# A change to a kernel

A Trainium2 kernel in raw Bass. Each change is traced through the code before it is run; then its result is given, and at the end why.

## The inputs

The reference program's inputs, by name, type and shape:

~~~text
dense_ctx: float32 [512, 16]
ids: int32 [512, 32]
tbl_0: float32 [125000, 128]
tbl_1: float32 [1250, 128]
tbl_2: float32 [1000, 128]
tbl_3: float32 [1250, 128]
tbl_4: float32 [12500, 128]
tbl_5: float32 [12500, 128]
tbl_6: float32 [1000, 128]
tbl_7: float32 [1000, 128]
tbl_8: float32 [12500, 128]
tbl_9: float32 [1000, 128]
tbl_10: float32 [1000, 128]
tbl_11: float32 [1250, 128]
tbl_12: float32 [1000, 128]
tbl_13: float32 [12500, 128]
tbl_14: float32 [1000, 128]
tbl_15: float32 [1000, 128]
tbl_16: float32 [1000, 128]
tbl_17: float32 [12500, 128]
tbl_18: float32 [1000, 128]
tbl_19: float32 [12500, 128]
tbl_20: float32 [12500, 128]
tbl_21: float32 [1250, 128]
tbl_22: float32 [12500, 128]
tbl_23: float32 [1250, 128]
tbl_24: float32 [1000, 128]
tbl_25: float32 [1000, 128]
tbl_26: float32 [1000, 128]
tbl_27: float32 [1250, 128]
tbl_28: float32 [1250, 128]
tbl_29: float32 [1000, 128]
tbl_30: float32 [1250, 128]
tbl_31: float32 [1250, 128]
W_top1: float32 [512, 512]
b_top1: float32 [512]
W_top2: float32 [512, 256]
b_top2: float32 [256]
W_top3: float32 [256, 1]
~~~

## The kernel

This version passes the check below. Lines that stand in the diff are not repeated here, as marked.

~~~python
from contextlib import ExitStack
import numpy as np
import concourse.bass as bass
from concourse import mybir
F32 = mybir.dt.float32
F32R = mybir.dt.float32r
F16 = mybir.dt.float16
I32 = mybir.dt.int32
U32 = mybir.dt.uint32
ALU = mybir.AluOpType
ACT = mybir.ActivationFunctionType
P = 128
FEATS = 32
HOT = 10
COLD = FEATS - HOT
DIM = 128
HOT_CHUNKS = 8
HOT_BUFS = 2
QUAD = 32
NQ = P // QUAD
BANK = 512
# ... lines 22 to 28 stand in the diff
UNIT = 2 * BLOCK
# ... lines 30 to 49 stand in the diff
            return ctx.enter_context(nc.sbuf_tensor(name, shape, dt))
        def psum(name, shape):
# ... lines 52 to 59 stand in the diff
        identity = sb("identity", [P, P])
# ... lines 61 to 68 stand in the diff
        high = [sb(f"high{i}", [P, HOT_CHUNKS, DIM], F32R) for i in range(HOT_BUFS)]
        low = [sb(f"low{i}", [P, HOT_CHUNKS, DIM], F32R) for i in range(HOT_BUFS)]
        one_hot = [sb(f"one_hot{i}", [P, HOT_CHUNKS, n_batch], F32R) for i in range(HOT_BUFS)]
        hot_t = sb("hot_t", [P, HOT, n_batch])
        emb_t = [sb(f"emb_t{i}", [P, BLOCK, FEATS]) for i in range(2)]
# ... lines 74 to 99 stand in the diff
        one_hot_ready = sem("one_hot_ready")
        high_ready = sem("high_ready")
        low_ready = sem("low_ready")
        hot_done = sem("hot_done")
# ... lines 104 to 109 stand in the diff
        dense_cleared = sem("dense_cleared")
        rows_known = sem("rows_known")
        idx_ready = sem("idx_ready")
        gather_waits = sem("gather_waits")
        gathered = [sem(f"gathered{i}") for i in range(BLOCKS * SETS)]
        transposed = sem("transposed")
        copied = [sem("even_copied"), sem("odd_copied")]
        hot_placed = sem("hot_placed")
        gram_ready = sem("gram_ready")
        pairs_low = sem("pairs_low")
        pairs_high = sem("pairs_high")
        h1_done = sem("h1_done")
        h1_ready = sem("h1_ready")
        h2_done = sem("h2_done")
        h2_ready = sem("h2_ready")
        y_done = sem("y_done")
        y_ready = sem("y_ready")
        stored = sem("stored")
# ... lines 128 to 135 stand in the diff
            def load_table(i, w):
                sp.dma_start(hot_table(i), hot_tables[bass.ds(i, 1), :, :, :].rearrange("i p c d -> (i p) c d")
                             ).then_inc(table_in[w], 16)
            for w in range(HOT_BUFS):
                load_ids(w, w)
                load_table(w, w)
            with sp.Fori(1, hot_turns) as j:
                for w in range(HOT_BUFS):
                    sp.wait_ge(table_in[w], j * 16)
                    load_table(j * HOT_BUFS + w, w)
                    sp.wait_ge(ids_16_ready, j * HOT_BUFS + (w + 1 - HOT_BUFS))
                    load_ids(j * HOT_BUFS + w, w)
            sp.dma_start(w1_sb[:], w1.rearrange("p (c n) -> p c n", c=CHUNKS)).then_inc(weights_in, 16)
            sp.dma_start(w2_sb[:], w2.rearrange("(k p) n -> p k n", p=P)).then_inc(weights_in, 16)
            sp.wait_ge(y_ready, n_batch // UNIT)
            sp.dma_start(out.rearrange("b o -> o b"), y[:]).then_inc(stored, 16)
            sp.wait_ge(stored, 16)
        @block.gpsimd
        def _(pool):
            nc.gpsimd.memset(identity[:], 0.0).then_inc(zeroed, 1)
            pool.wait_ge(zeroed, 1)
            nc.gpsimd.affine_select(out=identity[:], in_=identity[:], compare_op=ALU.not_equal, fill=1.0, base=0,
                                    pattern=[[-1, P]], channel_multiplier=1).then_inc(identity_ready, 1)
            def wait(signal, value):
                pool.wait_ge(signal, value)
                pool.sem_inc(gather_waits, 1)
            def gather_turn(t, first):
                for u in range(BLOCKS):
                    wait(idx_ready, t * BLOCKS + (u + 1))
                    for n in range(SETS):
                        if not first:
                            wait(transposed, t * (BLOCKS * SETS) + ((u - BLOCKS) * SETS + n + 1))
                        for k in range(SET_AT[n], SET_AT[n + 1]):
                            pool.indirect_dma_start(
                                rows[:, u * GATHERS + k, :], None, table,
                                bass.IndirectOffsetOnAxis(row_idx[:, u, k:k + 1].bitcast(U32), 0),
                            ).then_inc(gathered[u * SETS + n], 16)
# ... lines 173 to 210 stand in the diff
                    k = w
# ... lines 212 to 257 stand in the diff
                nc.scalar.copy(hot_id_16[:, i, :].rearrange("p h b -> p (h b)"), hot_id[w][:]).then_inc(ids_16_ready, 1)
            def round_high(j, w):
                act.wait_ge(hot_banks, j * HOT_BUFS + (w + 1))
                act.wait_ge(table_in[w], j * 16 + 16)
                act.wait_ge(ids_16_ready, j * HOT_BUFS + (w + 1))
                nc.scalar.copy(high[w][:], hot_table(j * HOT_BUFS + w)).then_inc(high_ready, 1)
# ... lines 264 to 299 stand in the diff
                    last = nc.scalar.activation(dst[:, m, :], src[:, m, :], ACT.Relu, bias=bias[:, m:m + 1])
                last.then_inc(ready, 1)
            def hidden1(t, v):
                hidden(h1, h1_ps, b1_sb, M1, t, v, h1_done, h1_ready)
            def hidden2(t, v):
                hidden(h2, h2_ps, b2_sb, M2, t, v, h2_done, h2_ready)
            def result(t, v):
                act.wait_ge(y_done, t * UNITS + (v + 1))
                nc.scalar.copy(y[:, bass.ds(t * TURN + v * UNIT, UNIT)], y_ps).then_inc(y_ready, 1)
# ... lines 309 to 392 stand in the diff
                    for k in range(M1):
                        last = nc.tensor.matmul(h2_ps[:, m, :], w2_sb[:, k, m * P:(m + 1) * P], h1[:, k, :],
                                                start=(k == 0), stop=(k == M1 - 1))
                last.then_inc(h2_done, 1)
            def layer3(t, v):
                pe.wait_ge(h2_ready, t * UNITS + (v + 1))
                for k in range(M2):
                    last = nc.tensor.matmul(y_ps, w3_sb[:, k:k + 1], h2[:, k, :],
                                            start=(k == 0), stop=(k == M2 - 1))
                last.then_inc(y_done, 1)
# ... lines 403 to 436 stand in the diff
    a = {name: np.asarray(value) for name, value in inputs.items()}
    tables = [a[f"tbl_{f}"] for f in range(FEATS)]
    n_batch = a["ids"].shape[0]
    blocks = n_batch // BLOCK
    small = [f for f in range(FEATS) if tables[f].shape[0] <= 1000]
    hot = small[-HOT:]
    cold = [f for f in range(FEATS) if f not in hot]
    slots = np.array(hot + cold)
    first_row = np.cumsum([0] + [tables[f].shape[0] for f in cold[:-1]]).astype(np.int32)
    by_gather = (PER_GATHER, BLOCK, blocks, GATHERS)
    ids = a["ids"][:, cold].reshape(blocks, BLOCK, GATHERS, PER_GATHER).transpose(3, 1, 0, 2)
    first = np.broadcast_to(first_row.reshape(GATHERS, PER_GATHER).T[:, None, None, :], by_gather)
    hot_tables = np.zeros((HOT, HOT_CHUNKS * P, DIM), tables[0].dtype)
    for n, f in enumerate(hot):
        hot_tables[n, :tables[f].shape[0]] = tables[f]
    w1 = a["W_top1"]
    i, j = np.triu_indices(FEATS, k=1)
    n_pairs = len(i)
    row_of = np.zeros((FEATS, FEATS), np.int64)
    row_of[i, j] = row_of[j, i] = np.arange(n_pairs)
# ... lines 457 to 476 stand in the diff
            for name, v in arrays.items()]
    out = nc.dram_tensor("out_dram", (n_batch, 1), F32, kind="ExternalOutput").ap()
    build_tower(nc, *args, out)
    result = run_bass_kernel_spmd(nc, [arrays], core_ids=[0])
    return result.results[0]["out_dram"]
~~~

## The check

Each version is built for the chip and then run in the instruction-level simulator with its race detector on. The run must end, and the outputs must be finite and agree with the reference within bounds. A version can fail by a data race, a semaphore race, a deadlock, NaN or inf, wrong values, a read of memory that it has not written, or a refusal by the build. The simulator fills memory that was never written with NaN and refuses most reads of bytes that still belong to an earlier tile.

## Change 1, to the kernel above

~~~diff
--- before.py
+++ after.py
@@ -22,7 +22,7 @@
 BLOCK = NQ * BANK // FEATS
 PER_GATHER = P // BLOCK
 GATHERS = COLD // PER_GATHER
-SET_SIZES = [3, 2, 4, 2]
+SET_SIZES = [3, 3, 3, 2]
 SETS = len(SET_SIZES)
 SET_AT = [sum(SET_SIZES[:n]) for n in range(SETS + 1)]
 CHUNKS = FEATS // NQ
@@ -30,20 +30,16 @@
 BLOCKS = 4
 TURN = BLOCKS * BLOCK
 UNITS = TURN // UNIT
+WARM_UP = 16
 assert UNITS == 2
-EARLY_SETS = 2
-EARLY_COLS = HOT + SET_AT[EARLY_SETS] * PER_GATHER
-EARLY = (0, EARLY_COLS // NQ)
-LATE = (EARLY_COLS // NQ, CHUNKS)
-ALL = (0, CHUNKS)
-assert SET_AT[SETS] == GATHERS and max(SET_SIZES) * P <= BANK and SETS % 2 == 0 and EARLY_COLS % NQ == 0
-def build_tower(nc, table, ids, first_rows, hot_tables, hot_ids, row_numbers, minus_last_row, dense, w1, b1, w2, b2, w3, out):
+assert SET_AT[SETS] == GATHERS and max(SET_SIZES) * P <= BANK and SETS % 2 == 0
+def build_tower(nc, table, ids_firsts, hot_tables, hot_ids, row_numbers, dense, w1, w2, biases_w3, out):
     n_batch = out.shape[0]
     n_dense = dense.shape[0]
     n_h1, n_h2 = w2.shape
     M1, M2 = n_h1 // P, n_h2 // P
     turns = n_batch // TURN
-    n_gathers = ids.shape[1]
+    n_gathers = ids_firsts.shape[1] // 2
     hot_turns = HOT // HOT_BUFS
     with ExitStack() as ctx:
         def sb(name, shape, dt=F32):
@@ -52,8 +48,7 @@
             return ctx.enter_context(nc.psum_tensor(name, shape, F32))
         def sem(name):
             return ctx.enter_context(nc.semaphore(name))
-        ids_sb = sb("ids_sb", [P, n_gathers], I32)
-        first_sb = sb("first_sb", [P, n_gathers], I32)
+        ids_firsts_sb = sb("ids_firsts_sb", [P, 2, n_gathers], I32)
         all_rows = sb("all_rows", [P, n_gathers], I32)
         row_idx = sb("row_idx", [P, BLOCKS, GATHERS], I32)
         rows = sb("rows", [P, BLOCKS * GATHERS, DIM])
@@ -61,8 +56,7 @@
         zero = sb("zero", [P, 1])
         unused = sb("unused", [P, 1])
         distance = sb("distance", [P, n_batch])
-        numbers_sb = sb("numbers_sb", [P, HOT_CHUNKS])
-        minus_last_sb = sb("minus_last_sb", [P, 1])
+        numbers_sb = sb("numbers_sb", [P, HOT_CHUNKS + 1])
         hot_id = [sb(f"hot_id{w}", [P, n_batch], I32) for w in range(HOT_BUFS)]
         hot_id_16 = sb("hot_id_16", [P, HOT, n_batch], F16)
         whole = sb("whole", [P, HOT, HOT_CHUNKS, DIM])
@@ -74,26 +68,29 @@
         pairs = sb("pairs", [P, CHUNKS, n_batch])
         w1_sb = sb("w1_sb", [P, CHUNKS, n_h1])
         w2_sb = sb("w2_sb", [P, M1, n_h2])
-        w3_sb = sb("w3_sb", [P, M2])
-        b1_sb = sb("b1_sb", [P, M1])
-        b2_sb = sb("b2_sb", [P, M2])
+        biases_w3_sb = sb("biases_w3_sb", [P, M1 + 2 * M2])
+        b1_sb = biases_w3_sb[:, 0:M1]
+        b2_sb = biases_w3_sb[:, M1:M1 + M2]
+        w3_sb = biases_w3_sb[:, M1 + M2:]
         h1 = sb("h1", [P, M1, UNIT])
         h2 = sb("h2", [P, M2, UNIT])
         y = sb("y", [1, n_batch])
         turned = [psum(f"turned{n}", [P, BANK // BLOCK, BLOCK]) for n in range(SETS)]
-        hot_ps = [turned[SETS - 1 - w][:].rearrange("p f s -> p (f s)") for w in range(HOT_BUFS)]
         gram = [psum(f"gram{i}", [P, BLOCK // NQ, FEATS]) for i in range(2)]
         h1_ps = psum("h1_ps", [P, M1, UNIT])
-        h2y_ps = psum("h2y_ps", [P, M2 + 1, UNIT])
+        h2y_ps = psum("h2y_ps", [P, BANK // UNIT, UNIT])
         h2_ps = h2y_ps[:, 0:M2, :]
         y_ps = h2y_ps[0:1, M2, :]
+        hot_ps = [bank[:].rearrange("p m s -> p (m s)") for bank in (h1_ps, h2y_ps)]
+        last_h1_ps = [turned[m][:, 0:UNIT // BLOCK, :].rearrange("p f s -> p (f s)") for m in range(M1)]
+        last_h2_ps = [h2y_ps[:, 0, :], h1_ps[:, 0, :]]
         def hot_table(i):
             return whole[:, bass.ds(i, 1), :, :].rearrange("p i c d -> p (i c) d")
         ids_in = sem("ids_in")
         numbers_in = sem("numbers_in")
         dense_in = sem("dense_in")
         weights_in = sem("weights_in")
-        n_weights = 5
+        n_weights = 3
         table_in = [sem(f"table_in{w}") for w in range(HOT_BUFS)]
         hot_id_in = [sem(f"hot_id_in{w}") for w in range(HOT_BUFS)]
         ids_16_ready = sem("ids_16_ready")
@@ -104,6 +101,10 @@
         hot_banks = sem("hot_banks")
         zeroed = sem("zeroed")
         zero_ready = sem("zero_ready")
+        last_h1_done = sem("last_h1_done")
+        last_h1_ready = sem("last_h1_ready")
+        last_h2_done = sem("last_h2_done")
+        last_h2_ready = sem("last_h2_ready")
         distance_ready = sem("distance_ready")
         last_chunk_ready = sem("last_chunk_ready")
         identity_ready = sem("identity_ready")
@@ -128,8 +129,6 @@
         block = ctx.enter_context(nc.Block())
         @block.sync
         def _(sp):
-            sp.dma_start(ids_sb[:], ids).then_inc(ids_in, 16)
-            sp.dma_start(first_sb[:], first_rows).then_inc(ids_in, 16)
             def load_ids(i, w):
                 sp.dma_start(hot_id[w][:], hot_ids[bass.ds(i, 1), :].broadcast_to([P, n_batch])
                              ).then_inc(hot_id_in[w], 16)
@@ -173,38 +172,38 @@
             gather_turn(0, True)
             with pool.Fori(1, turns) as t:
                 gather_turn(t, False)
-        def copy_sets(eng, copy, parity, t, u, sets=range(SETS)):
+        def copy_sets(eng, copy, parities, t, u, sets=range(SETS)):
             for n in sets:
-                if n % 2 != parity:
+                if n % 2 not in parities:
                     continue
                 eng.wait_ge(transposed, t * (BLOCKS * SETS) + (u * SETS + n + 1))
                 first, end = HOT + SET_AT[n] * PER_GATHER, HOT + SET_AT[n + 1] * PER_GATHER
                 copy(emb_t[u % 2][:, :, first:end].rearrange("p s f -> p f s"),
-                     turned[n][:, 0:end - first, :]).then_inc(copied[parity], 1)
-        def move_pairs(eng, copy, samples, t, u, done, chunks):
-            eng.wait_ge(gram_ready, t * BLOCKS + (u + (2 if chunks == LATE else 1)))
+                     turned[n][:, 0:end - first, :]).then_inc(copied[n % 2], 1)
+        def move_pairs(eng, copy, samples, t, u, done):
+            eng.wait_ge(gram_ready, t * BLOCKS + (u + 1))
             start = t * TURN + u * BLOCK
             for s in samples:
                 for q in range(NQ):
-                    c0 = 1 if q == 0 and chunks[0] == 0 else chunks[0]
+                    c0 = 1 if q == 0 else 0
                     src = gram[u % 2][s * QUAD:(s + 1) * QUAD, :, :].rearrange("p g (c q) -> p c g q", q=NQ)
-                    dst = pairs[q * QUAD:(q + 1) * QUAD, c0:chunks[1], bass.ds(start, BLOCK)]
+                    dst = pairs[q * QUAD:(q + 1) * QUAD, c0:CHUNKS, bass.ds(start, BLOCK)]
                     dst = dst.rearrange("p c (g s) -> p c g s", s=NQ)
-                    last = copy(dst[:, :, :, s], src[:, c0:chunks[1], :, q])
+                    last = copy(dst[:, :, :, s], src[:, c0:CHUNKS, :, q])
             last.then_inc(done, 1)
         @block.vector
         def _(dve):
             nc.vector.memset(zero[:], 0.0).then_inc(zero_ready, 1)
             nc.vector.memset(pairs[0:QUAD, 0, :], 0.0).then_inc(dense_cleared, 1)
-            dve.wait_ge(ids_in, 32)
-            nc.vector.tensor_tensor(all_rows[:], ids_sb[:], first_sb[:], ALU.add).then_inc(rows_known, 1)
+            dve.wait_ge(ids_in, 16)
+            nc.vector.tensor_tensor(all_rows[:], ids_firsts_sb[:, 0, :], ids_firsts_sb[:, 1, :], ALU.add).then_inc(rows_known, 1)
             dve.wait_ge(rows_known, 1)
             def number_rows(t, u):
                 nc.vector.tensor_copy(row_idx[:, u, :], all_rows[:, bass.ds(t * (BLOCKS * GATHERS) + u * GATHERS, GATHERS)]
                                       ).then_inc(idx_ready, 1)
             for u in range(BLOCKS):
                 number_rows(0, u)
-            dve.wait_ge(numbers_in, 32)
+            dve.wait_ge(numbers_in, 16)
             with dve.Fori(0, hot_turns) as j:
                 for w in range(HOT_BUFS):
                     i = j * HOT_BUFS + w
@@ -212,46 +211,40 @@
                     dve.wait_ge(hot_banks, i + 1)
                     dve.wait_ge(ids_16_ready, i + 1)
                     for c in range(HOT_CHUNKS - 1):
-                        last = nc.vector.tensor_scalar(
+                        nc.vector.tensor_scalar(
                             one_hot[k][:, c, :], hot_id_16[:, bass.ds(i, 1), :].rearrange("p h b -> p (h b)"),
-                            numbers_sb[:, c:c + 1], None, ALU.is_equal)
-                    last.then_inc(one_hot_ready, 1)
+                            numbers_sb[:, c:c + 1], None, ALU.is_equal).then_inc(one_hot_ready, 1)
                     dve.wait_ge(high_ready, i + 1)
                     nc.vector.tensor_tensor(low[k][:], hot_table(i), high[k][:].bitcast(F32), ALU.subtract
                                             ).then_inc(low_ready, 1)
-            def copy_block(t, u, sets=range(SETS)):
-                copy_sets(dve, nc.vector.tensor_copy, 0, t, u, sets)
-            def move_block(t, u, chunks=ALL):
-                move_pairs(dve, nc.vector.tensor_copy, range(NQ // 2, NQ), t, u, pairs_high, chunks)
+            def copy_block(t, u):
+                copy_sets(dve, nc.vector.tensor_copy, (0,), t, u)
+            def move_block(t, u):
+                move_pairs(dve, nc.vector.tensor_copy, range(NQ // 2, NQ), t, u, pairs_high)
+            def number_next(t, u):
+                dve.wait_ge(transposed, t * (BLOCKS * SETS) + (u + 1) * SETS)
+                number_rows(t + 1, u)
             def turn(t, last):
+                if not last:
+                    number_next(t, 0)
+                    number_next(t, 1)
                 for v in range(UNITS):
-                    split = last and v == UNITS - 1
-                    for u in (2 * v, 2 * v + 1):
-                        copy_block(t, u, range(EARLY_SETS if split and u % 2 else SETS))
-                        if not last:
-                            dve.wait_ge(transposed, t * (BLOCKS * SETS) + (u + 1) * SETS)
-                            number_rows(t + 1, u)
                     move_block(t, 2 * v)
-                    if split:
-                        move_block(t, 2 * v + 1, EARLY)
-                        copy_block(t, 2 * v + 1, range(EARLY_SETS, SETS))
-                        move_block(t, 2 * v + 1, LATE)
-                    else:
-                        move_block(t, 2 * v + 1)
+                    move_block(t, 2 * v + 1)
+                    if not (last and v == UNITS - 1):
+                        for u in (2 * v + 2, 2 * v + 3):
+                            copy_block(t, u)
+                            if v == 0 and not last:
+                                number_next(t, u)
             with dve.Fori(0, turns - 1) as t:
                 turn(t, False)
             turn(turns - 1, True)
         @block.scalar
         def _(act):
+            act.dma_start(ids_firsts_sb[:], ids_firsts.rearrange("p (a n) -> p a n", a=2)).then_inc(ids_in, 16)
             act.dma_start(numbers_sb[:], row_numbers).then_inc(numbers_in, 16)
-            act.dma_start(minus_last_sb[:], minus_last_row).then_inc(numbers_in, 16)
             act.wait_ge(zero_ready, 1)
             nc.scalar.activation(unused[:], zero[:], ACT.Relu)
-            act.dma_start(w3_sb[:], w3).then_inc(weights_in, 16)
-            act.dma_start(b1_sb[:], b1).then_inc(weights_in, 16)
-            act.dma_start(b2_sb[:], b2).then_inc(weights_in, 16)
-            act.wait_ge(dense_cleared, 1)
-            act.dma_start(pairs[0:n_dense, 0, :], dense).then_inc(dense_in, 16)
             def convert_ids(j, w):
                 act.wait_ge(hot_id_in[w], j * 16 + 16)
                 i = bass.ds(j * HOT_BUFS + w, 1)
@@ -264,36 +257,45 @@
             def last_chunk(j, w):
                 i = j * HOT_BUFS + w
                 nc.scalar.activation(distance[:], hot_id_16[:, bass.ds(i, 1), :].rearrange("p h b -> p (h b)"),
-                                     ACT.Square, bias=minus_last_sb[:, 0:1]).then_inc(distance_ready, 1)
+                                     ACT.Square, bias=numbers_sb[:, HOT_CHUNKS:]).then_inc(distance_ready, 1)
                 act.wait_ge(distance_ready, i + 1)
                 nc.scalar.activation(one_hot[w][:, HOT_CHUNKS - 1, :], distance[:], ACT.Relu, bias=1.0,
                                      scale=-1.0).then_inc(last_chunk_ready, 1)
-            act.wait_ge(numbers_in, 32)
+            act.wait_ge(numbers_in, 16)
             for w in range(HOT_BUFS):
                 convert_ids(0, w)
                 round_high(0, w)
                 last_chunk(0, w)
-            def hot_turn(j, last):
+            act.dma_start(biases_w3_sb[:], biases_w3).then_inc(weights_in, 16)
+            act.wait_ge(dense_cleared, 1)
+            act.dma_start(pairs[0:n_dense, 0, :], dense).then_inc(dense_in, 16)
+            def hot_turn(j, last, early_block=None):
                 for w in range(HOT_BUFS):
                     if not last:
                         convert_ids(j + 1, w)
+                    if early_block is not None:
+                        copy_sets(act, nc.scalar.copy, (0, 1), 0, early_block,
+                                  range(w * SETS // HOT_BUFS, (w + 1) * SETS // HOT_BUFS))
                     act.wait_ge(hot_done, j * HOT_BUFS + (w + 1))
                     nc.scalar.copy(hot_t[:, bass.ds(j * HOT_BUFS + w, 1), :].rearrange("p h b -> p (h b)"),
                                    hot_ps[w]).then_inc(hot_banks, 1)
                     if not last:
                         round_high(j + 1, w)
                         last_chunk(j + 1, w)
-            with act.Fori(0, hot_turns - 1) as j:
+            with act.Fori(0, hot_turns - 2) as j:
                 hot_turn(j, False)
-            hot_turn(hot_turns - 1, True)
+            hot_turn(hot_turns - 2, False, 0)
+            hot_turn(hot_turns - 1, True, 1)
             act.wait_ge(hot_banks, HOT_BUFS + HOT)
             act.wait_ge(weights_in, 16 * n_weights)
-            def fill_block(t, u, sets=range(SETS)):
+            def fill_block(t, u):
                 nc.scalar.copy(emb_t[u % 2][:, :, 0:HOT].rearrange("p s f -> p f s"),
                                hot_t[:, :, bass.ds(t * TURN + u * BLOCK, BLOCK)]).then_inc(hot_placed, 1)
-                copy_sets(act, nc.scalar.copy, 1, t, u, sets)
-            def move_block(t, u, chunks=ALL):
-                move_pairs(act, nc.scalar.copy, range(NQ // 2), t, u, pairs_low, chunks)
+            def copy_block(t, u):
+                fill_block(t, u)
+                copy_sets(act, nc.scalar.copy, (1,), t, u)
+            def move_block(t, u):
+                move_pairs(act, nc.scalar.copy, range(NQ // 2), t, u, pairs_low)
             def hidden(dst, src, bias, tiles, t, v, done, ready):
                 act.wait_ge(done, t * UNITS + (v + 1))
                 for m in range(tiles):
@@ -309,84 +311,93 @@
             def turn(t, first, last):
                 for v in range(UNITS):
                     before = (t, v - 1) if v else (t - 1, UNITS - 1)
-                    before2 = (t - 1, v)
-                    split = last and v == UNITS - 1
-                    fill_block(t, 2 * v)
-                    if not first:
-                        result(*before2)
-                    fill_block(t, 2 * v + 1, range(EARLY_SETS if split else SETS))
-                    if v or not first:
-                        hidden1(*before)
                     move_block(t, 2 * v)
-                    move_block(t, 2 * v + 1, EARLY if split else ALL)
+                    move_block(t, 2 * v + 1)
+                    if not (last and v == UNITS - 1):
+                        copy_block(t, 2 * v + 2)
                     if v or not first:
                         hidden2(*before)
-                    if split:
-                        copy_sets(act, nc.scalar.copy, 1, t, 2 * v + 1, range(EARLY_SETS, SETS))
-                        move_block(t, 2 * v + 1, LATE)
-                        result(*before)
+                    if not (last and v == UNITS - 1):
+                        fill_block(t, 2 * v + 3)
+                        hidden1(t, v)
+                        copy_sets(act, nc.scalar.copy, (1,), t, 2 * v + 3)
+                        if v or not first:
+                            result(*before)
+            fill_block(0, 0)
+            fill_block(0, 1)
             turn(0, True, False)
             if turns > 2:
                 with act.Fori(1, turns - 1) as t:
                     turn(t, False, False)
             turn(turns - 1, False, True)
-            hidden1(turns - 1, UNITS - 1)
-            hidden2(turns - 1, UNITS - 1)
+            for m in range(M1):
+                act.wait_ge(last_h1_done, m + 1)
+                nc.scalar.activation(h1[:, m, :], last_h1_ps[m], ACT.Relu, bias=b1_sb[:, m:m + 1]
+                                     ).then_inc(last_h1_ready, 1)
+            result(turns - 1, UNITS - 2)
+            for m in range(M2):
+                act.wait_ge(last_h2_done, m + 1)
+                nc.scalar.activation(h2[:, m, :], last_h2_ps[m], ACT.Relu, bias=b2_sb[:, m:m + 1]
+                                     ).then_inc(last_h2_ready, 1)
             result(turns - 1, UNITS - 1)
         @block.tensor
         def _(pe):
             pe.sem_inc(hot_banks, HOT_BUFS)
-            with pe.Fori(0, hot_turns) as j:
+            pe.wait_ge(identity_ready, 1)
+            for _ in range(WARM_UP):
+                nc.tensor.transpose(turned[0][:, 0:P // BLOCK, :], identity[:], identity[:])
+            def hot_turn(j):
                 for w in range(HOT_BUFS):
-                    pe.wait_ge(hot_banks, j * HOT_BUFS + (w + 1))
-                    k = w
-                    pe.wait_ge(one_hot_ready, j * HOT_BUFS + (w + 1))
-                    parts = [(high[k], high_ready), (low[k], low_ready)]
+                    i = j * HOT_BUFS + w
+                    pe.wait_ge(hot_banks, i + 1)
+                    parts = [(high[w], high_ready), (low[w], low_ready)]
                     for n, (part, ready) in enumerate(parts):
-                        pe.wait_ge(ready, j * HOT_BUFS + (w + 1))
+                        pe.wait_ge(ready, i + 1)
                         for c in range(HOT_CHUNKS):
-                            if n == 0 and c == HOT_CHUNKS - 1:
-                                pe.wait_ge(last_chunk_ready, j * HOT_BUFS + (w + 1))
-                            last = nc.tensor.matmul(hot_ps[k], part[:, c, :], one_hot[k][:, c, :],
+                            if n == 0:
+                                if c < HOT_CHUNKS - 1:
+                                    pe.wait_ge(one_hot_ready, i * (HOT_CHUNKS - 1) + (c + 1))
+                                else:
+                                    pe.wait_ge(last_chunk_ready, i + 1)
+                            last = nc.tensor.matmul(hot_ps[w], part[:, c, :], one_hot[w][:, c, :],
                                                     start=(n == 0 and c == 0),
                                                     stop=(n == len(parts) - 1 and c == HOT_CHUNKS - 1))
                     last.then_inc(hot_done, 1)
-            def transpose_block(t, u, first, sets=range(SETS)):
-                for n in sets:
-                    pe.wait_ge(gathered[u * SETS + n], t * (16 * SET_SIZES[n]) + 16 * SET_SIZES[n])
-                    if u or not first:
+            def transpose_block(t, u, first=False):
+                for n in range(SETS):
+                    turn_on, place = divmod(u, BLOCKS)
+                    pe.wait_ge(gathered[place * SETS + n], (t + turn_on) * (16 * SET_SIZES[n]) + 16 * SET_SIZES[n])
+                    if not first:
                         pe.wait_ge(copied[n % 2], t * (BLOCKS * SETS // 2) + ((u - 1) * SETS // 2 + n // 2 + 1))
                     for k in range(SET_SIZES[n]):
                         last = nc.tensor.transpose(
                             turned[n][:, k * PER_GATHER:(k + 1) * PER_GATHER, :],
-                            rows[:, u * GATHERS + SET_AT[n] + k, :], identity[:])
+                            rows[:, place * GATHERS + SET_AT[n] + k, :], identity[:])
                     last.then_inc(transposed, 1)
-            def gram_block(t, u, chunks=ALL):
-                sets = u * SETS + (EARLY_SETS if chunks == EARLY else SETS)
-                pe.wait_ge(copied[0], t * (BLOCKS * SETS // 2) + (sets + 1) // 2)
-                pe.wait_ge(copied[1], t * (BLOCKS * SETS // 2) + sets // 2)
+            def gram_block(t, u):
+                sets = (u + 1) * SETS // 2
+                pe.wait_ge(copied[0], t * (BLOCKS * SETS // 2) + sets)
+                pe.wait_ge(copied[1], t * (BLOCKS * SETS // 2) + sets)
                 pe.wait_ge(hot_placed, t * BLOCKS + (u + 1))
                 for g in range(BLOCK // NQ):
                     for s in range(NQ):
                         x = emb_t[u % 2][:, g * NQ + s, :]
-                        cols = slice(chunks[0] * NQ, chunks[1] * NQ)
-                        last = nc.tensor.matmul(gram[u % 2][s * QUAD:(s + 1) * QUAD, g, cols], x, x[:, cols],
+                        last = nc.tensor.matmul(gram[u % 2][s * QUAD:(s + 1) * QUAD, g, :], x, x,
                                                 start=True, stop=True)
                 last.then_inc(gram_ready, 1)
-            def layer1(t, v, chunks=ALL, tiles=range(M1)):
+            def pairs_wait(t, v):
                 pe.wait_ge(weights_in, 16 * n_weights)
                 pe.wait_ge(dense_in, 16)
-                blocks = t * BLOCKS + (2 * v + (3 if chunks == LATE else 2))
-                pe.wait_ge(pairs_low, blocks)
-                pe.wait_ge(pairs_high, blocks)
-                for m in tiles:
-                    for c in range(*chunks):
+                pe.wait_ge(pairs_low, t * BLOCKS + (2 * v + 2))
+                pe.wait_ge(pairs_high, t * BLOCKS + (2 * v + 2))
+            def layer1(t, v):
+                pairs_wait(t, v)
+                for m in range(M1):
+                    for c in range(CHUNKS):
                         last = nc.tensor.matmul(h1_ps[:, m, :], w1_sb[:, c, m * P:(m + 1) * P],
                                                 pairs[:, c, bass.ds(t * TURN + v * UNIT, UNIT)],
-                                                start=(m == 0 and c == 0), stop=(c == CHUNKS - 1),
-                                                skip_group_check=True)
-                if chunks[1] == CHUNKS:
-                    last.then_inc(h1_done, 1)
+                                                start=(c == 0), stop=(c == CHUNKS - 1))
+                last.then_inc(h1_done, 1)
             def layer2(t, v):
                 pe.wait_ge(h1_ready, t * UNITS + (v + 1))
                 for m in range(M2):
@@ -403,34 +414,50 @@
             def turn(t, first, last):
                 for v in range(UNITS):
                     before = (t, v - 1) if v else (t - 1, UNITS - 1)
-                    before2 = (t - 1, v)
-                    split = last and v == UNITS - 1
-                    transpose_block(t, 2 * v, first)
-                    if not first:
-                        layer3(*before2)
-                    if v or not first:
-                        layer1(*before)
-                    transpose_block(t, 2 * v + 1, first, range(EARLY_SETS if split else SETS))
+                    last_unit = last and v == UNITS - 1
+                    if first and v == 0:
+                        transpose_block(t, 2)
                     gram_block(t, 2 * v)
-                    gram_block(t, 2 * v + 1, EARLY if split else ALL)
+                    gram_block(t, 2 * v + 1)
+                    if not last_unit and not (first and v == 0):
+                        transpose_block(t, 2 * v + 2)
                     if v or not first:
                         layer2(*before)
-                    if split:
-                        layer1(t, v, EARLY, range(M1 // 2))
-                        transpose_block(t, 2 * v + 1, first, range(EARLY_SETS, SETS))
-                        gram_block(t, 2 * v + 1, LATE)
-                        layer3(*before)
-                        layer1(t, v, EARLY, range(M1 // 2, M1))
-                        layer1(t, v, LATE)
-            pe.wait_ge(identity_ready, 1)
+                    if not last_unit:
+                        layer1(t, v)
+                        transpose_block(t, 2 * v + 3)
+                        if v or not first:
+                            layer3(*before)
+            with pe.Fori(0, hot_turns - 2) as j:
+                hot_turn(j)
+            transpose_block(0, 0, True)
+            hot_turn(hot_turns - 2)
+            transpose_block(0, 1)
+            hot_turn(hot_turns - 1)
             pe.wait_ge(hot_banks, HOT_BUFS + HOT)
             turn(0, True, False)
             if turns > 2:
                 with pe.Fori(1, turns - 1) as t:
                     turn(t, False, False)
             turn(turns - 1, False, True)
-            layer2(turns - 1, UNITS - 1)
-            layer3(turns - 1, UNITS - 1)
+            pairs_wait(turns - 1, UNITS - 1)
+            for m in range(M1):
+                for c in range(CHUNKS):
+                    last = nc.tensor.matmul(last_h1_ps[m], w1_sb[:, c, m * P:(m + 1) * P],
+                                            pairs[:, c, n_batch - UNIT:], start=(c == 0), stop=(c == CHUNKS - 1))
+                last.then_inc(last_h1_done, 1)
+            layer3(turns - 1, UNITS - 2)
+            for k in range(M1):
+                pe.wait_ge(last_h1_ready, k + 1)
+                for m in range(M2):
+                    last = nc.tensor.matmul(last_h2_ps[m], w2_sb[:, k, m * P:(m + 1) * P], h1[:, k, :],
+                                            start=(k == 0), stop=(k == M1 - 1))
+                    if k == M1 - 1:
+                        last.then_inc(last_h2_done, 1)
+            for k in range(M2):
+                pe.wait_ge(last_h2_ready, k + 1)
+                last = nc.tensor.matmul(y_ps, w3_sb[:, k:k + 1], h2[:, k, :], start=(k == 0), stop=(k == M2 - 1))
+            last.then_inc(y_done, 1)
 def kernel(**inputs):
     import concourse.bacc as bacc
     from concourse.bass_utils import run_bass_kernel_spmd
@@ -457,20 +484,18 @@
     w1_placed = np.zeros((NQ, QUAD, CHUNKS, w1.shape[1]), w1.dtype)
     w1_placed[j % NQ, i, j // NQ] = w1[row_of[slots[i], slots[j]]]
     w1_placed[0, :w1.shape[0] - n_pairs, 0] = w1[n_pairs:]
+    row_numbers = np.arange(P * HOT_CHUNKS, dtype=np.float32).reshape(P, HOT_CHUNKS)
+    row_numbers = np.concatenate([row_numbers, -row_numbers[:, -1:]], axis=1)
     arrays = {
         "table_dram": np.concatenate([tables[f] for f in cold]),
-        "ids_dram": np.ascontiguousarray(ids).reshape(P, -1),
-        "first_rows_dram": np.ascontiguousarray(first).reshape(P, -1),
+        "ids_firsts_dram": np.concatenate([ids.reshape(P, -1), first.reshape(P, -1)], axis=1),
         "hot_tables_dram": hot_tables.reshape(HOT, P, HOT_CHUNKS, DIM),
         "hot_ids_dram": np.ascontiguousarray(a["ids"][:, hot].T),
-        "row_numbers_dram": np.arange(P * HOT_CHUNKS, dtype=np.float32).reshape(P, HOT_CHUNKS),
-        "minus_last_row_dram": -np.arange(HOT_CHUNKS - 1, P * HOT_CHUNKS, HOT_CHUNKS, dtype=np.float32).reshape(P, 1),
+        "row_numbers_dram": row_numbers,
         "dense_dram": np.ascontiguousarray(a["dense_ctx"].T),
         "w1_dram": w1_placed.reshape(P, -1),
-        "b1_dram": np.ascontiguousarray(a["b_top1"].reshape(-1, P).T),
         "w2_dram": a["W_top2"],
-        "b2_dram": np.ascontiguousarray(a["b_top2"].reshape(-1, P).T),
-        "w3_dram": np.ascontiguousarray(a["W_top3"].reshape(-1, P).T),
+        "biases_w3_dram": np.concatenate([a[name].reshape(-1, P).T for name in ("b_top1", "b_top2", "W_top3")], axis=1),
     }
     nc = bacc.Bacc("TRN2", target_bir_lowering=False, num_devices=1)
     args = [nc.dram_tensor(name, v.shape, mybir.dt.from_np(v.dtype), kind="ExternalInput").ap()
~~~

### Trace

1. Hunks in order.
- `SET_SIZES` becomes [3,3,3,2], so `SET_AT` = 0,3,6,9,11. The EARLY/LATE split goes and `WARM_UP` = 16 comes.
- `ids_firsts_sb`, `numbers_sb` (9 columns) and `biases_w3_sb` merge inputs; `n_weights` = 3.
- `hot_ps` moves to the banks `h1_ps` and `h2y_ps`; `last_h1_ps` lies in `turned[m]`; `last_h2_ps` = `h2y_ps[:,0]`, `h1_ps[:,0]`.
- Four `last_*` semaphores; the ids load moves from SP to ScalarE.
- `copy_sets` takes parities; `move_pairs` loses `chunks`.
- VectorE: `one_hot_ready` per chunk, new `turn`.
- ScalarE: copies blocks 0 and 1 in hot turns 3 and 4, new `turn`, new tail.
- TensorE: warm-up, early transposes, new `turn`, new tail.
- Host arrays are concatenated.

2. Numbers. BLOCK = 64, PER_GATHER = 2, GATHERS = 11, UNIT = 128, TURN = 256. The old `hot_ps` was 8×64 = 512 wide against `one_hot` of width `n_batch`, so n_batch = 512 and turns = 2. The new `hot_ps[0]` needs M1 = 4, which matches the four `turned` banks, and `last_h2_ps` implies M2 = 2. PSUM holds 4 + 2 + 1 + 1 = 8 banks; `h2y_ps` grows to 4×128 fp32 = 2 KiB, one full bank. `h2_ps` is columns 0–255 on all partitions, `y_ps` is columns 256–383 on partition 0 of that same bank.

3. Loads. `ids_in` has one DMA and a wait for 16; `numbers_in` likewise; `weights_in` has w1, w2 and `biases_w3`, and both consumers wait for 48. Column 8 of `row_numbers` is −(8p+7), the old `minus_last_row`. `dense` still follows `act.wait_ge(dense_cleared, 1)` and `pairs_wait` keeps `dense_in`. Counts agree.

4. `one_hot_ready`. Seven increments per table, all from VectorE. TensorE waits `i * 7 + (c + 1)`: 1..7 for i = 0, 29..35 for i = 4, 64..70 for i = 9. Chunk 7 waits `last_chunk_ready` ≥ i+1. The reuse of `hot_ps[w]` stays behind `pe.wait_ge(hot_banks, i + 1)`.

5. Can the hot phase lock up? TensorE order: hot turns 0–2, transpose block 0, hot turn 3, transpose block 1, hot turn 4. ScalarE hot turn 3, w = 0, waits `transposed` ≥ 1, 2, which needs only gathers and hot turn 2. Its w = 1 copies sets 2, 3 after `hot_done` ≥ 7 and `hot_banks` ≥ 9 (2 + 7 copies). Transpose block 1 waits `copied[0]` ≥ 1, `copied[1]` ≥ 1, then 2 and 2, all from ScalarE hot turn 3. ScalarE hot turn 4 waits `transposed` 5..8, issued before TensorE hot turn 4. No cycle. The warm-up writes `turned[0]` after `identity_ready`; the Trainium skill, "TensorE: Matmul & The Clock Gate", states that matmuls start and end in program order, so block 0's transposes overwrite it later.

6. `copied[0]` now has two incrementers: ScalarE for values 1–4, VectorE from 5. Can they mix? VectorE's `copy_block(0, 2)` follows `move_block(0, 1)`, which waits `gram_ready` ≥ 2, and `gram_block(0, 1)` waited `copied[0]` ≥ 4. That wait separates them. The same `gram_ready` wait protects `emb_t[0]` and `emb_t[1]` from copies of blocks 2 and 3 on both engines.

7. Main order, TensorE: T2, G0, G1, L1(0,0), T3; G2, G3, T4, L2(0,0), L1(0,1), T5, L3(0,0); G4, G5, T6, L2(0,1), L1(1,0), T7, L3(0,1); G6, G7, L2(1,0). ScalarE: moves 0, 1, copy 2, fill 3, hidden1(0,0), sets 3; moves 2, 3, copy 4, hidden2(0,0), fill 5, hidden1(0,1), sets 5, result(0,0); moves 4, 5, and so on. T4 has `divmod(4, 4)` = (1, 0) and waits `gathered[n]` ≥ 96 for size 3; the turn-1 gathers wait `idx_ready` ≥ 5, given by `number_next(0, 0)` after `transposed` ≥ 4. G2 rewrites `gram[0]` after L1(0,0) waited `pairs_low` and `pairs_high` ≥ 2. L1(0,1) rewrites `h1_ps` after L2(0,0) waited `h1_ready` ≥ 1. These close.

8. Bank `h2y_ps`. `result(0,0)` waits `y_done` ≥ 1 and runs `nc.scalar.copy(y[...], y_ps)`, a read in quadrant 0. L2(0,1) writes `h2_ps[:, m, :]` on all four quadrants of that bank. What orders the two? Apart from T6's waits on `gathered`, TensorE's waits between L3(0,0) and L2(0,1) are:
- G4, G5: `copied` ≥ 10, 12 and `hot_placed` ≥ 5, 6.
- T6: `copied` ≥ 11, 12, the copies of block 5.
- L2(0,1): `pe.wait_ge(h1_ready, 2)`.
On ScalarE each of its increments among those is issued before `result(*before)`, the last line of the unit; those of `copied[0]` come from VectorE, which never waits on `y_ready`. TensorE never waits on `y_ready`; only SP does. In the other direction `result(0,0)` waits for nothing later than L3(0,0). In the old code `result(*before2)` stood ahead of `hidden1(*before)`, so the `h1_ready` wait covered it; the change puts it behind. The Trainium skill, "PSUM — Partial Sum Buffer", states that two engines on one bank and quadrant collide even on disjoint columns. The read and the write are unordered, and the pair result(0,1) against L2(1,0) repeats it (`h1_ready` ≥ 3, `copied` ≥ 16).

9. Tail, same bank. ScalarE runs four `last_h1` activations and then `result(1,0)`. TensorE's matmul into `last_h2_ps[0]` = `h2y_ps[:, 0, :]` for k = 3 waits `last_h1_ready` ≥ 4, the increment just before `result(1,0)`. Both are released by the same activation, so here the read of `y_ps` and the write to the bank lie next to each other in time as well: a third unordered pair.

10. Remaining tail accesses. `last_h1_ps[m]` overwrites `turned[m]` after G7 waited `copied` ≥ 16 on both parities. `h1` is rewritten after `last_h1_done`, which follows L2(1,0); `h2` after `last_h2_done`, which follows L3(1,0). The two interleaved groups sit in different banks, so each `start=(k == 0)` clears only its own bits. `h1_ps[:, 0, :]` was last read by hidden1(1,0), covered by `h1_ready` ≥ 3. The last two `y_ps` matmuls wait `last_h2_ready` ≥ 1 and ≥ 2. `y_done` and `y_ready` both reach 4 = 512 // 128.

11. Weighing. Counts, shapes and values hold and no deadlock appears. The fault is the ScalarE read of `y_ps` with no order against TensorE writes into the same bank and quadrant, first at result(0,0) against L2(0,1), again at result(0,1) and in the tail. The bytes are disjoint, so a pass remains possible if only byte overlap is reported; the check names bank conflicts, and the old order kept these accesses apart. The run is expected to stop on a PSUM bank conflict in `h2y_ps`.

Verdict before the run: it fails with a data race (chance of passing: 24 in 100).

### Result

The version failed with a data race.

~~~text
PsumBankConflict: PSUM bank conflict (core 0): PE WRITE(h2y_ps) and the earlier Activation READ(h2y_ps) both use PSUM bank 7, partitions 0-31, and nothing orders them: the earlier instruction is Activation instruction #120 and engine PE is only synchronized with Activation instructions through #119.
Prior Instruction I-847 : ACT TensorCopy wait:S[y_done]>=1 out=[dt.float32@y_set:[[512, 1], [1, 128]]] in=[dt.float32@h2y_ps_set+256:[[512, 1], [1, 128]]]  update:S[y_ready]++1
Current Instruction I-1767 :  PE Matmult wait:S[h1_ready]>=2 out=[dt.float32@h2y_ps_set:[[512, 128], [1, 128]]] in=[dt.float32@h1_set:[[512, 128], [1, 128]], dt.float32@w2_sb_set:[[1024, 128], [1, 128]]] start_tensor_calc=True stop_tensor_calc=False tile_size=(128, 128) tile_position=(0, 0) 
~~~

## Trying a fix

Step 8 found this: I-847 is result(0,0) reading `y_ps` at offset 256, I-1767 the L2(0,1) matmul into `h2y_ps`. Its wait `h1_ready` >= 2 reaches Activation #119; the read is #120. TensorE needs `y_ready` there, for result(0,1), and in step 9's tail.

~~~diff
--- before.py
+++ after.py
@@ -422,4 +422,6 @@
                     if not last_unit and not (first and v == 0):
                         transpose_block(t, 2 * v + 2)
+                    if not first:
+                        pe.wait_ge(y_ready, t * UNITS + (v - 1))
                     if v or not first:
                         layer2(*before)
@@ -448,4 +450,5 @@
                 last.then_inc(last_h1_done, 1)
             layer3(turns - 1, UNITS - 2)
+            pe.wait_ge(y_ready, turns * UNITS - 1)
             for k in range(M1):
                 pe.wait_ge(last_h1_ready, k + 1)
~~~

The waits are `y_ready` >= 1 before L2(0,1), 2 before L2(1,0) and 3 before the first `last_h2_ps` matmul, so every earlier read of `y_ps` is finished. Each awaited result needs only TensorE work issued before its wait; the tail's result(1,0) follows four activations whose matmuls are already issued. No cycle appears. The main risk is a second fault in unprinted lines or elsewhere in the new order. Chance of passing: 87 in 100.

The patched version passed the check.

The run confirms that the three `y_ready` waits remove the conflict; no run tested either hunk alone, and none was on a chip. It cures the fault. In the tail, result(1,0) follows all four activations, so the `last_h1_ready` waits no longer stagger the matmuls, and `last_h2_ps[1]` in `h1_ps` is held too. "reaches Activation #119" is false of `h1_ready`: #119 is the block 5 set copy, through `copied[1]` ≥ 12.

## Why change 1 failed

The rule comes from the Trainium skill, "PSUM — Partial Sum Buffer": two engines must be kept apart per bank and quadrant, even on disjoint columns. In the earlier kernel `result(*before2)` stood ahead of `hidden1(*before)`, so the `h1_ready` wait covered it. By that page, an overlap on a chip raises a collision error and can give the reader wrong data; whether the two overlap in time there is not run.

The trace in hindsight. Step 8 decided it. One clause of step 11 is false: it says that the check names bank conflicts, but the printed check names a data race and no bank conflict. Step 2 inferred n_batch = 512, M1 = 4 and M2 = 2 from shapes; the printed patterns (offset 256, rows of 512, `w2_sb` row 1024) fit. The doubt in step 11, that only byte overlap might be reported, is settled: disjoint columns of one bank are reported. The later pairs, result(0,1) against L2(1,0) and the tail pair of step 9, were not reached in the failing run. The tail pair begins before the matmul that step 9 names: the k = 0 matmul into `last_h2_ps[0]` waits only `last_h1_ready` ≥ 1. The patched version orders both, through `y_ready` ≥ 2 and ≥ 3.

To carry over. When a PSUM evacuation is moved later in an engine's program and its tile shares a bank with another matmul output, check that semaphore waits still order the next TensorE write to that bank and quadrant after the moved read, even if the columns are disjoint.
